# A change to a kernel

A Trainium2 kernel in Tile for eight cores. Each change is traced through the code before it is run; then its result is given, and at the end why.

## The inputs

From the reference program:

~~~python
kernel_name = 'mk_flamingo_gated_d1_seqx_r4_44239e'
~~~

The reference program's inputs, by name, type and shape, before any split over the cores:

~~~text
x: bfloat16 [16, 128, 256]
ctx_1024: bfloat16 [16, 128, 256]
g_xattn: bfloat16 [1]
g_ffn: bfloat16 [1]
L0_ffn_router_w: bfloat16 [256, 8]
L0_ffn_w1: bfloat16 [8, 256, 1024]
L0_ffn_b1: bfloat16 [8, 1024]
L0_ffn_w2: bfloat16 [8, 1024, 256]
L0_ffn_b2: bfloat16 [8, 256]
~~~

## The kernel

This version passes the check below. Lines that stand in the diff are not repeated here, as marked.

~~~python
import numpy as np
import ml_dtypes
import concourse.bass as bass
import concourse.tile as tile
from concourse import libnrt, mybir
BF = mybir.dt.bfloat16
F32 = mybir.dt.float32
U32 = mybir.dt.uint32
I32 = mybir.dt.int32
ACTF = mybir.ActivationFunctionType
ALU = mybir.AluOpType
P = 128
D = 256
S = 128
NB = 2
# ... lines 16 to 22 stand in the diff
def input_shard_spec():
    return {"x": (CORES, None, None), "ctx_1024": (CORES, None, None)}
def _tables():
    heads, hd = 16, 16
    half = hd // 2
    gam = 1.0 - np.exp(np.linspace(np.log(1.0 / 32.0), np.log(1.0 / 512.0), heads))
    base = (np.arange(0, hd, 2, dtype=np.float64) + 0.4 * hd) / (1.4 * hd)
    pos = np.arange(S, dtype=np.float64)
    scale = base[None, :] ** (pos / 512.0)[:, None]
    inv = 1.0 / 10000.0 ** (np.arange(half, dtype=np.float64) / half)
    ang = pos[:, None] * inv[None, :]
    sgn = np.tile(np.array([-1.0, 1.0]), half)
    dec = gam[None, :] ** (pos - 64.0)[:, None]
    out = []
    for down in (True, False):
        sc = 1.0 / scale if down else scale
        dc = 1.0 / dec if down else dec
        cos = np.repeat(np.cos(ang) * sc, 2, axis=-1)
        sin = np.repeat(np.sin(ang) * sc, 2, axis=-1) * sgn[None, :]
        out.append((dc[:, :, None] * cos[:, None, :]).reshape(S, D))
        out.append((dc[:, :, None] * sin[:, None, :]).reshape(S, D))
    return out
def _bf(a):
    return np.ascontiguousarray(a.astype(np.float32)).astype(ml_dtypes.bfloat16)
def _pack(cols):
    off, pos, parts = {}, 0, []
    for k, v in cols.items():
        off[k] = (pos, v.shape[1])
        parts.append(v)
        pos += v.shape[1]
        if pos % 2:
            parts.append(np.zeros((P, 1)))
            pos += 1
    return np.concatenate(parts, axis=1), off
def _consts():
    p = np.arange(P)
    ml = p % 64
    a = {}
    a["ident"] = np.eye(P)
    ev = ((p // 16) % 2 == 0).astype(np.float64)[:, None]
    a["even"] = np.concatenate([ev, 1.0 - ev], axis=1)
    a["causal"] = (ml[:, None] <= np.arange(64)[None, :]).astype(np.float64)
    a["bdiag"] = (p[:, None] // 16 == p[None, :] // 16).astype(np.float64)
    b = {}
    b["tri"] = (p[:, None] < p[None, :]).astype(np.float64) - BIG * np.eye(P)
    b["iota8"] = np.tile(np.arange(E, dtype=np.float64)[None, :], (P, 1))
    return _pack(a), _pack(b)
def kernel(tc, ins, outs):
    nc = tc.nc
    (ca, offa), (cb, offb) = _consts()
    tabs = _tables()
    tk_dram = nc.inline_tensor(_bf(np.concatenate(tabs[0:2], axis=1)), name="rope_k")
    ca = np.concatenate([ca] + tabs[2:4], axis=1)
    ca_dram = nc.inline_tensor(_bf(ca), name="const_a")
# ... lines 77 to 110 stand in the diff
    nc.sync.dma_start(out=xs[:], in_=x.rearrange("b s d -> s b d"))
    tk = sb.tile([P, 2, D], BF, name="tk")
    nc.scalar.dma_start(out=tk[:], in_=tk_dram[:].rearrange("p (a d) -> p a d", a=2))
    gx = sb.tile([P, 2], BF, name="gx")
    cx = sb.tile([P, NB, D], BF, name="cx")
    nc.sync.dma_start(out=cx[:], in_=ctx.rearrange("b s d -> s b d"))
    nc.scalar.dma_start(out=gx[:, 0:1], in_=ins["g_xattn"].rearrange("(o n) -> o n", o=1).to_broadcast([P, 1]))
    cat = sb.tile([P, ca.shape[1]], BF, name="cat")
    tq = cat[:, ca.shape[1] - 2 * D:].rearrange("p (a d) -> p a d", a=2)
    nc.sync.dma_start(out=cat[:], in_=ca_dram[:])
# ... lines 121 to 145 stand in the diff
            return cat[:, o:o + n]
        o, n = offb[k]
        return cbt[:, o:o + n]
    nc.scalar.preload_act_table(ACTF.Gelu)
    ones = sb.tile([P, P], BF, name="ones")
    iotac = sb.tile([P, C], BF, name="iotac")
    dum = sb.tile([P, P], BF, name="dum")
    nc.vector.memset(dum[:], 0.0)
# ... lines 154 to 163 stand in the diff
    tg = sb.tile([P, 2], F32, name="tg")
    nc.scalar.activation(tg[:, 0:1], gx[:, 0:1], ACTF.Tanh)
    bst = sb.tile([P, NB, 6], F32, name="bst")
    mv = sb.tile([P, NB, 2], F32, name="mv")
    rs = sb.tile([P, NB], F32, name="rs")
    ve = sb.tile([P, NB], F32, name="ve")
    rsg = sb.tile([P, NB], F32, name="rsg")
    for b in range(NB):
        nc.vector.bn_stats(bst[:, b, :], xs[:, b, :])
    for b in range(NB):
        nc.vector.bn_aggr(mv[:, b, :], bst[:, b, :])
# ... lines 175 to 181 stand in the diff
    def pairs(ap):
        return ap.rearrange("p (i two) -> p i two", two=2)
    def rope(pr, src, tab, b):
        nc.vector.tensor_tensor(pr[b][:, 0, :], src, tab[:, 0, :], ALU.mult)
        nc.vector.tensor_tensor(pairs(pr[b][:, 1, :]), pairs(src)[:, :, ::-1], pairs(tab[:, 1, :]), ALU.mult)
    kp = [sb.tile([P, 2, D], BF, name=f"kp{b}") for b in range(NB)]
    qp = [sb.tile([P, 2, D], BF, name=f"qp{b}") for b in range(NB)]
    xc = [sb.tile([P, D], BF, name=f"xc{b}") for b in range(NB)]
    for b in range(NB):
        rope(kp, cx[:, b, :], tk, b)
    for b in range(NB):
        nc.vector.tensor_scalar(xc[b][:], xs[:, b, :], mv[:, b, 0:1], rsg[:, b:b + 1], ALU.subtract, ALU.mult)
    for b in range(NB):
        rope(qp, xc[b][:], tq, b)
    kT = sb.tile([P, 4, P], BF, name="kT")
    qT = [sb.tile([P, 2, 2, P], BF, name=f"qT{b}") for b in range(NB)]
    sm = [[sb.tile([P, 4, 64], BF, name=f"sm{b}{r}") for r in range(4)] for b in range(NB)]
    stt = sb.tile([P, 4, P], BF, name="stt")
    x1 = [sb.tile([P, D], BF, name=f"x1_{b}") for b in range(NB)]
    bst2 = sb.tile([P, NB, 6], F32, name="bst2")
    mv2 = sb.tile([P, NB, 2], F32, name="mv2")
    rs2 = sb.tile([P, NB], F32, name="rs2")
    ve2 = sb.tile([P, NB], F32, name="ve2")
    whl = sb.tile([P, 2, 2, E], BF, name="whl")
    with tc.psum_pool(name="psa", bufs=1) as psa:
        def bank(k, w=512):
            return psa.tile([P, w], F32, name=k, tag="s", bufs=4)
        o = [psa.tile([P, D], F32, name=f"o{b}", tag=f"o{b}") for b in range(NB)]
        def tp(k, shape, nm, dt=F32):
            return psa.tile(shape, dt, name=nm, tag=f"tp{k}")
        def turn(dst, pr, c):
            cs = slice(c * P, (c + 1) * P)
            nc.tensor.matmul(dst, lhsT=pr[:, 0, cs], rhs=cv("ident"), start=True, stop=False)
            nc.tensor.matmul(dst, lhsT=pr[:, 1, cs], rhs=cv("ident"), start=False, stop=True)
        spin(bank("wet"), 8)
        tpk = psa.tile([P, 4, P], F32, name="tpk", tag="s", bufs=4)
        for b in range(NB):
            for c in range(2):
                turn(tpk[:, 2 * b + c, :], kp[b], c)
        nc.scalar.copy(kT[:], tpk[:])
        st = psa.tile([P, 4, P], F32, name="st", tag="s", bufs=4)
        for b in range(NB):
            for c in range(2):
                cs = slice(c * P, (c + 1) * P)
                nc.tensor.matmul(st[:, 2 * b + c, :], lhsT=kp[b][0:64, 0, cs], rhs=cx[0:64, b, cs], start=True, stop=False)
                nc.tensor.matmul(st[:, 2 * b + c, :], lhsT=kp[b][0:64, 1, cs], rhs=cx[0:64, b, cs], start=False, stop=True)
        nc.vector.tensor_tensor(stt[:], st[:], cv("bdiag").unsqueeze(1).to_broadcast([P, 4, P]), ALU.mult)
        tpq = [tp(b, [P, 2, P], f"tpq{b}") for b in range(NB)]
        for b in range(NB):
            for c in range(2):
                turn(tpq[b][:, c, :], qp[b], c)
        for b in range(NB):
            nc.tensor.matmul(o[b][:], lhsT=cv("ident"), rhs=xs[:, b, :], start=True, stop=False, skip_group_check=True)
        wm = psa.tile([P, E], F32, name="wm", tag="s", bufs=4)
        for c in range(2):
            nc.tensor.matmul(wm[:], lhsT=ones, rhs=wr[:, c, :], start=(c == 0), stop=(c == 1))
        for par in range(2):
            nc.scalar.activation(qT[0][:, :, par, :], tpq[0][:], ACTF.Copy, scale=ev[:, par:par + 1])
# ... lines 240 to 246 stand in the diff
        nc.scalar.activation(wmm[:], wm[:], ACTF.Copy, scale=1.0 / D)
        nc.scalar.activation(tg[:, 1:2], gx[:, 1:2], ACTF.Tanh)
        spin(bank("wet"), 4)
        sps = [[None] * 4 for _ in range(NB)]
        def score(b, r):
            if b == 1 and r < 2:
                sps[b][r] = tp(r, [P, 4, 64], f"sps{b}{r}")
            else:
                sps[b][r] = psa.tile([P, 4, 64], F32, name=f"sps{b}{r}", tag="s", bufs=4)
            for c in range(2):
                for blk in range(2):
                    nc.tensor.matmul(
                        sps[b][r][64 * blk:64 * blk + 64, 2 * c:2 * c + 2, :],
                        lhsT=kT[32 * r:32 * r + 32, 2 * b + c, 64 * blk:64 * blk + 64],
                        rhs=qT[b][32 * r:32 * r + 32, c, :, 64 * blk:64 * blk + 64],
                        start=True, stop=True)
        def past(b):
            for c in range(2):
                for par in range(2):
                    nc.tensor.matmul(o[b][64:128, c * P:(c + 1) * P], lhsT=qT[b][:, c, par, 64:128], rhs=stt[:, 2 * b + c, :],
                                     start=False, stop=False, skip_group_check=True)
        for r in range(4):
            score(0, r)
        for r in range(2):
            score(1, r)
        past(0)
        past(1)
        for r in range(2, 4):
            score(1, r)
        cau = cv("causal").unsqueeze(1).to_broadcast([P, 4, 64])
        for b, r in ((0, 1), (0, 2), (1, 0), (1, 1), (1, 2)):
            nc.scalar.copy(sm[b][r][:], sps[b][r][:])
        for b, r in ((0, 0), (0, 3)):
            nc.vector.tensor_tensor(sm[b][r][:], sps[b][r][:], cau, ALU.mult)
        nc.gpsimd.tensor_tensor(sm[0][1][:], sm[0][1][:], cau, ALU.mult)
        nc.vector.tensor_tensor(sm[0][2][:], sm[0][2][:], cau, ALU.mult)
        nc.vector.tensor_tensor(sm[1][0][:], sm[1][0][:], cau, ALU.mult)
        nc.vector.tensor_tensor(sm[1][3][:], sps[1][3][:], cau, ALU.mult)
        nc.gpsimd.tensor_tensor(sm[1][1][:, 0:2, :], sm[1][1][:, 0:2, :], cau[:, 0:2, :], ALU.mult)
        nc.vector.tensor_tensor(sm[1][2][:], sm[1][2][:], cau, ALU.mult)
        nc.vector.tensor_tensor(sm[1][1][:, 2:4, :], sm[1][1][:, 2:4, :], cau[:, 2:4, :], ALU.mult)
        def attend(b, rows):
            for r in rows:
                for c in range(2):
                    for par in range(2):
                        h = c * 8 + r * 2 + par
                        for blk in range(2):
                            nc.tensor.matmul(
                                o[b][64 * blk:64 * blk + 64, h * 16:h * 16 + 16],
                                lhsT=sm[b][r][64 * blk:64 * blk + 64, 2 * c + par, :],
                                rhs=cx[64 * blk:64 * blk + 64, b, h * 16:h * 16 + 16],
                                start=False, stop=True, skip_group_check=True)
# ... lines 299 to 305 stand in the diff
        attend(1, (0, 3))
        nc.vector.bn_stats(bst2[:, 0, :], x1[0][:])
        def turn_x1(b):
            xtp[b] = tp(b, [P, 2, P], f"xtp{b}", BF)
            x1T[b] = sb.tile([P, 2, P], BF, name=f"x1T{b}")
            for c in range(2):
                nc.tensor.transpose(xtp[b][:, c, :], x1[b][:, c * P:(c + 1) * P], cv("ident"))
            nc.scalar.copy(x1T[b][:], xtp[b][:])
        attend(1, (2, 1))
        nc.scalar.copy(x1[1][:], o[1][:])
        spin(bank("wet"), 1)
        turn_x1(0)
        spin(bank("wet"), 1, 384)
        nc.vector.bn_aggr(mv2[:, 0, :], bst2[:, 0, :])
        nc.vector.bn_stats(bst2[:, 1, :], x1[1][:])
        turn_x1(1)
# ... lines 322 to 327 stand in the diff
        ngm = sb.tile([P, 1], F32, name="ngm")
        nc.gpsimd.tensor_scalar(ngm[:], mv2[:, 1, 0:1], -1.0, None, ALU.mult)
        nc.gpsimd.tensor_tensor(rs2[:], ve2[:], mhalf[:], ALU.pow)
        xn = [sb.tile([P, D], BF, name=f"xn{b}") for b in range(NB)]
        lg = [tp(0, [P, E], "lg0"), psa.tile([P, E], F32, name="lg1", tag="s", bufs=4)]
        for b in range(NB):
            k = 0
            for c in range(2):
                for hl in range(2):
                    nc.tensor.matmul(lg[b][:], lhsT=x1T[b][:, c, :], rhs=whl[:, hl, c, :], start=(k == 0), stop=(k == 3))
                    k += 1
        ops = [psa.tile([P, D], F32, name=f"ops{b}", tag=f"o{b}") for b in range(NB)]
        for b in range(NB):
            nc.tensor.matmul(ops[b][:], lhsT=cv("ident"), rhs=x1[b][:], start=True, stop=False, skip_group_check=True)
        spin(bank("wet"), 2)
        m8 = sb.tile([P, NB, 8], F32, name="m8")
        i8 = sb.tile([P, NB, 8], U32, name="i8")
# ... lines 345 to 371 stand in the diff
        th = sb.tile([P, NB], F32, name="th")
        nc.scalar.activation(th[:], dl[:], ACTF.Tanh, scale=0.5)
        wt = sb.tile([P, NB, 2], F32, name="wt")
        nc.gpsimd.tensor_scalar(wt[:, :, 0], th[:], 0.5, 0.5, ALU.mult, ALU.add)
        nc.gpsimd.tensor_scalar(wt[:, :, 1], th[:], -0.5, 0.5, ALU.mult, ALU.add)
        nc.gpsimd.tensor_scalar(wt[:], wt[:], tg[:, 1:2], None, ALU.mult)
        d12 = sb.tile([P, NB, 2, E], F32, name="d12")
# ... lines 379 to 502 stand in the diff
            xnT = sb.tile([P, 2, NB * P], BF, name="xnT")
            tx = ring([P, 2, NB * P], "tx", BF)
            for c in range(2):
                for b in range(NB):
                    nc.tensor.transpose(tx[:, c, b * P:(b + 1) * P], xn[b][:, c * P:(c + 1) * P], cv("ident"))
            nc.scalar.copy(xnT[:], tx[:])
            gf = sb.tile([P, NB, E], F32, name="gf")
# ... lines 510 to 561 stand in the diff
~~~

## The check

Each version is built for the chip and then run in the instruction-level simulator with its race detector on. The run must end, and the outputs must be finite and agree with the reference within bounds. A version can fail by a data race, a semaphore race, a deadlock, NaN or inf, wrong values, a read of memory that it has not written, or a refusal by the build. The simulator fills memory that was never written with NaN and refuses most reads of bytes that still belong to an earlier tile. Tile gives a tile its slot at its first write; tiles of one tag take their slots in the order in which the code first writes them, while other ready work may be reordered; a deadlock over slots is found when the kernel is built.

## Change 1, to the kernel above

~~~diff
--- before.py
+++ after.py
@@ -16,7 +16,7 @@
 E = 8
 H = 1024
 HC = 8
-C = 128
+C = 64
 BIG = 256.0
 EPS = 1e-5
 CORES = ("core_a", "core_b", "hbm")
@@ -77,34 +77,42 @@
     cb_dram = nc.inline_tensor(_bf(cb), name="const_b")
     with tc.sbuf_pool(name="sb", bufs=1) as sb:
         fin = [sb.tile([P, D], BF, name=f"fin{b}") for b in range(NB)]
-        with tc.manual_schedule():
-            _compute(tc, sb, ins, fin, offa, offb, ca, cb, tk_dram, ca_dram, cb_dram)
-        _gather(tc, sb, outs[0], fin)
-def _gather(tc, sb, out, fin):
+        every = [sb.tile([P, 8, D], BF, name=f"every{b}") for b in range(NB)]
+        rx = [sb.tile([P, 8, 2 * C], BF, name=f"rx{b}") for b in range(NB)]
+        yr = [sb.tile([P, 8, 2 * C], BF, name=f"yr{b}") for b in range(NB)]
+        crx = sb.tile([1, 8, NB], I32, name="crx")
+        shared = [t[:] for t in (*every, *rx, *yr, crx)]
+        with tc.collective(replica_groups=[list(range(8))], shared_outs=shared, sems=9) as cc:
+            with tc.manual_schedule():
+                _compute(tc, cc, sb, ins, fin, rx, yr, crx, offa, offb, ca, cb, tk_dram, ca_dram, cb_dram)
+            _gather(tc, cc, outs[0], fin, every)
+def _gather(tc, cc, out, fin, every):
     nc = tc.nc
-    every = [sb.tile([P, 8, D], BF, name=f"every{b}") for b in range(NB)]
+    sems = cc.sems[5:9]
     ov = out.rearrange("(r b) s d -> b s r d", r=8)
-    with tc.collective(replica_groups=[list(range(8))], shared_outs=[every[0][:], every[1][:]], sems=4) as cc:
-        for arm in tc.SwitchCoreId([mybir.EngineType.Pool, mybir.EngineType.SP], n=256):
-            me = arm.logical % 8
-            phys = [libnrt.logical_to_physical_core_id(arm.logical - me + r, arm.node_id_4, trn_type="TRN2") for r in range(8)]
-            assert phys[me] == arm.pa.phys
-            mask = [libnrt.get_dma_mask_from_physical(p, phys[0]) for p in phys]
-            if me == 0:
-                cc.wait_entry_barrier(synchronizes=[every[0][:], every[1][:]])
-                for b in range(NB):
-                    nc.sync.dma_start(out=ov[b, :, 0, :], in_=fin[b][:])
-                for k in range(4):
-                    b, rows = k // 2, slice(64 * (k % 2), 64 * (k % 2) + 64)
-                    cc.wait_inc(cc.sems[k], sum(bin(m).count("1") for m in mask[1:]), acquire=[every[b][rows, 1:8, :]])
-                    nc.sync.dma_start(out=ov[b, rows, 1:8, :], in_=every[b][rows, 1:8, :])
-            else:
-                pa = libnrt.PhysicalAddress.from_phys(phys[0], node_id=arm.node_id_4)
-                for k in range(4):
-                    b, rows = k // 2, slice(64 * (k % 2), 64 * (k % 2) + 64)
-                    cc.remote_dma(every[b][rows, me, :], fin[b][rows, :], remote_sem=cc.sems[k], pid=pa.pnc, routing_id=pa.rid,
-                                  dma_engine_mask=mask[me])
-def _compute(tc, sb, ins, fin, offa, offb, ca, cb, tk_dram, ca_dram, cb_dram):
+    for arm in tc.SwitchCoreId([mybir.EngineType.Pool, mybir.EngineType.SP], n=256):
+        me = arm.logical % 8
+        phys = [libnrt.logical_to_physical_core_id(arm.logical - me + r, arm.node_id_4, trn_type="TRN2") for r in range(8)]
+        assert phys[me] == arm.pa.phys
+        mask = [libnrt.get_dma_mask_from_physical(p, phys[0]) for p in phys]
+        full = max(bin(m).count("1") for m in mask)
+        far = [int(bin(m).count("1") < full) for m in mask]
+        if me == 0:
+            for b in range(NB):
+                nc.sync.dma_start(out=ov[b, :, 0, :], in_=fin[b][:])
+            for b in range(NB):
+                for f in (1, 0):
+                    rs_ = [r for r in range(1, 8) if far[r] == f]
+                    lo, hi = rs_[0], rs_[-1] + 1
+                    assert rs_ == list(range(lo, hi))
+                    cc.wait_inc(sems[2 * f + b], sum(bin(mask[r]).count("1") for r in rs_), acquire=[every[b][:, lo:hi, :]])
+                    nc.sync.dma_start(out=ov[b, :, lo:hi, :], in_=every[b][:, lo:hi, :])
+        else:
+            pa = libnrt.PhysicalAddress.from_phys(phys[0], node_id=arm.node_id_4)
+            for b in range(NB):
+                cc.remote_dma(every[b][:, me, :], fin[b][:], remote_sem=sems[2 * far[me] + b], pid=pa.pnc, routing_id=pa.rid,
+                              dma_engine_mask=mask[me])
+def _compute(tc, cc, sb, ins, fin, rx, yr, crx, offa, offb, ca, cb, tk_dram, ca_dram, cb_dram):
     nc = tc.nc
     x, ctx = ins["x"], ins["ctx_1024"]
     xs = sb.tile([P, NB, D], BF, name="xs")
@@ -121,25 +129,18 @@
     wr = sb.tile([P, 2, E], BF, name="wr")
     b1r = sb.tile([P, P], BF, name="b1r")
     cbt = sb.tile([P, cb.shape[1]], BF, name="cbt")
-    b2 = sb.tile([E, D], BF, name="b2")
     nc.vector.memset(b1r[64:128, :], 0.0)
     nc.gpsimd.dma_start(out=wr[:], in_=ins["L0_ffn_router_w"].rearrange("(c p) e -> p c e", p=P))
     nc.gpsimd.dma_start(out=cbt[:], in_=cb_dram[:])
     nc.scalar.dma_start(out=gx[:, 1:2], in_=ins["g_ffn"].rearrange("(o n) -> o n", o=1).to_broadcast([P, 1]))
     nc.gpsimd.dma_start(out=b1r[0:64, :], in_=ins["L0_ffn_b1"].rearrange("e (c p) -> (e c) p", p=P))
-    w1 = [sb.tile([P, 2, H], BF, name=f"w1_{e}") for e in range(E)]
-    w2 = [sb.tile([P, HC, D], BF, name=f"w2_{e}") for e in range(E)]
-    def load1(e):
-        nc.sync.dma_start(out=w1[e][:], in_=ins["L0_ffn_w1"][e].rearrange("(c p) h -> p c h", p=P))
-    def load2(e, parts=1):
-        n = HC // parts
-        for i in range(parts):
-            nc.sync.dma_start(out=w2[e][:, i * n:(i + 1) * n, :], in_=ins["L0_ffn_w2"][e].rearrange("(c p) d -> p c d", p=P)[:, i * n:(i + 1) * n, :])
-    load1(0)
-    for e in range(1, E):
-        load1(e)
-        load2(e - 1)
-    load2(E - 1, 4)
+    nc.gpsimd.dma_start(out=b1r[64:80, :], in_=ins["L0_ffn_b2"].rearrange("e (c p) -> (e c) p", p=P))
+    mine_p = nc.gpsimd.partition_id()
+    mine = nc.sync.partition_id()
+    w1 = sb.tile([P, 2, H], BF, name="w1")
+    w2 = sb.tile([P, HC, D], BF, name="w2")
+    nc.sync.dma_start(out=w1[:], in_=ins["L0_ffn_w1"][bass.ds(mine, 1)].rearrange("o (c p) h -> p (o c) h", p=P))
+    nc.sync.dma_start(out=w2[:], in_=ins["L0_ffn_w2"][bass.ds(mine, 1)].rearrange("o (c p) d -> p (o c) d", p=P))
     def cv(k):
         if k in offa:
             o, n = offa[k]
@@ -154,10 +155,8 @@
     mhalf = sb.tile([P, NB], F32, name="mhalf")
     nc.vector.memset(mhalf[:], -0.5)
     nc.vector.memset(ones[:], 1.0)
-    hbuf, ybuf = [], []
-    for t in range(2):
-        hbuf.append(sb.tile([P, HC, C], BF, name=f"hT{t}"))
-        ybuf.append(sb.tile([P, 2, C], BF, name=f"yT{t}"))
+    hT = [sb.tile([P, HC, 8, C], BF, name=f"hT{b}") for b in range(NB)]
+    yT = [sb.tile([P, 8, 2, C], BF, name=f"yT{b}") for b in range(NB)]
     def spin(bank, n, w=512):
         for _ in range(n):
             nc.tensor.matmul(bank[:, 0:w], lhsT=dum[:], rhs=dum[:, 0:1].to_broadcast([P, w]), start=True, stop=True, skip_group_check=True)
@@ -175,7 +174,6 @@
     nc.vector.tensor_scalar(ve[:], mv[:, :, 1], EPS, None, ALU.add)
     nc.gpsimd.tensor_tensor(rs[:], ve[:], mhalf[:], ALU.pow)
     nc.gpsimd.tensor_tensor(rsg[:], rs[:], tg[:, 0:1].to_broadcast([P, NB]), ALU.mult)
-    nc.gpsimd.dma_start(out=b2[:], in_=ins["L0_ffn_b2"][:, :])
     ev = sb.tile([P, 2], F32, name="ev")
     nc.gpsimd.tensor_copy(ev[:], cv("even"))
     nc.gpsimd.iota(iotac[:], pattern=[[1, C]], base=-int(BIG), channel_multiplier=0, allow_small_or_imprecise_dtypes=True)
@@ -240,7 +238,7 @@
         nc.vector.tensor_scalar(qT[1][:, :, 1, :], tpq[1][:], ev[:, 1:2], None, ALU.mult)
         nc.scalar.activation(qT[1][:, :, 0, :], tpq[1][:], ACTF.Copy, scale=ev[:, 0:1])
         for t in range(2):
-            nc.gpsimd.memset(ybuf[t][:], 0.0)
+            nc.gpsimd.memset(yT[t][:], 0.0)
         b1T = sb.tile([P, P], F32, name="b1T")
         wmm = sb.tile([P, E], F32, name="wmm")
         wcf = sb.tile([P, 2, E], F32, name="wcf")
@@ -299,7 +297,6 @@
         nc.gpsimd.tensor_tensor(wcf[:], wr[:], wmm[:].unsqueeze(1).to_broadcast([P, 2, E]), ALU.subtract)
         nc.gpsimd.tensor_copy(whl[:, 0, :, :], wcf[:])
         nc.gpsimd.tensor_tensor(whl[:, 1, :, :], wcf[:], whl[:, 0, :, :], ALU.subtract)
-        nc.gpsimd.memset(hbuf[(E - 1) % 2][:], 0.0)
         attend(0, (0, 3, 2, 1))
         xtp, x1T = [None] * NB, [None] * NB
         nc.scalar.copy(x1[0][:], o[0][:])
@@ -322,6 +319,9 @@
         b1p = psa.tile([P, P], BF, name="b1p", tag="s", bufs=4)
         nc.tensor.transpose(b1p[:], b1r[:], cv("ident"))
         nc.scalar.copy(b1T[:], b1p[:])
+        bown = sb.tile([P, HC + 2], F32, name="bown")
+        nc.gpsimd.tensor_copy(bown[:, 0:HC], b1T[:, bass.ds(mine_p * HC, HC)])
+        nc.gpsimd.tensor_copy(bown[:, HC:HC + 2], b1T[:, bass.ds(mine_p * 2 + E * HC, 2)])
         spin(bank("wet"), 1)
         nc.vector.bn_aggr(mv2[:, 1, :], bst2[:, 1, :])
         nc.vector.tensor_scalar(ve2[:], mv2[:, :, 1], EPS, None, ALU.add)
@@ -345,27 +345,49 @@
         def top(b):
             nc.vector.max(m8[:, b, :], lg[b][:])
             nc.vector.max_index(i8[:, b, :], m8[:, b, :], lg[b][:])
-        top(0)
-        top(1)
         s12 = sb.tile([P, NB, 2, E], BF, name="s12")
-        nc.vector.tensor_tensor(s12[:], cv("iota8").unsqueeze(1).unsqueeze(1).to_broadcast([P, NB, 2, E]),
-                                i8[:, :, 0:2].unsqueeze(3).to_broadcast([P, NB, 2, E]), ALU.is_equal)
-        rk = tp(1, [P, NB, E], "rk")
+        rk = [tp(1, [P, E], "rk0"), psa.tile([P, E], F32, name="rk1", tag="s", bufs=4)]
+        for b in range(NB):
+            top(b)
+            nc.vector.tensor_tensor(s12[:, b], cv("iota8").unsqueeze(1).to_broadcast([P, 2, E]),
+                                    i8[:, b, 0:2].unsqueeze(2).to_broadcast([P, 2, E]), ALU.is_equal)
+            for k in range(2):
+                nc.tensor.matmul(rk[b][:], lhsT=cv("tri"), rhs=s12[:, b, k, :], start=(k == 0), stop=(k == 1))
+        ct = psa.tile([1, NB, E], F32, name="ct", tag="s", bufs=4)
         for k in range(2):
-            nc.tensor.matmul(rk[:, 0, :], lhsT=cv("tri"), rhs=s12[:, 0, k, :], start=(k == 0), stop=(k == 1))
-        for k in range(2):
-            nc.tensor.matmul(rk[:, 1, :], lhsT=ones, rhs=s12[:, 0, k, :], start=(k == 0), stop=False)
-        for k in range(2):
-            nc.tensor.matmul(rk[:, 1, :], lhsT=cv("tri"), rhs=s12[:, 1, k, :], start=False, stop=(k == 1))
-        ct = psa.tile([1, E], F32, name="ct", tag="s", bufs=4)
-        for k in range(4):
-            nc.tensor.matmul(ct[:], lhsT=ones[:, 0:1], rhs=s12[:, k // 2, k % 2, :], start=(k == 0), stop=(k == 3))
-        rkm = sb.tile([P, NB, E], BF, name="rkm")
+            nc.tensor.matmul(ct[:], lhsT=ones[:, 0:1], rhs=s12[:, :, k, :], start=(k == 0), stop=(k == 1))
         spin(bank("wet"), 2)
         nmr = sb.tile([P, 1], F32, name="nmr")
         nc.gpsimd.tensor_tensor(nmr[:], ngm[:], rs2[:, 1:2], ALU.mult)
         nc.vector.tensor_scalar(xn[0][:], x1[0][:], mv2[:, 0, 0:1], rs2[:, 0:1], ALU.subtract, ALU.mult)
         nc.scalar.activation(xn[1][:], x1[1][:], ACTF.Identity, bias=nmr[:], scale=rs2[:, 1:2])
+        pes, xds = [None] * NB, [None] * NB
+        ctx_ = sb.tile([1, 8, NB], I32, name="ctx_")
+        cni = sb.tile([1, 1], I32, name="cni")
+        cnr = sb.tile([1, NB], I32, name="cnr")
+        def disp(b):
+            pes[b] = sb.tile([P, E, C], BF, name=f"pes{b}")
+            nc.vector.tensor_tensor(pes[b][:], iotac.unsqueeze(1).to_broadcast([P, E, C]),
+                                    rk[b].unsqueeze(2).to_broadcast([P, E, C]), ALU.is_equal)
+            xds[b] = sb.tile([P, E, 2 * C], BF, name=f"xds{b}")
+            for c in range(2):
+                xd = psa.tile([P, E, C], F32, name="xd", tag="s", bufs=4)
+                nc.tensor.matmul(xd[:], lhsT=xn[b][:, c * P:(c + 1) * P], rhs=pes[b][:], start=True, stop=True)
+                dst = xds[b][:, :, c * C:(c + 1) * C]
+                if c == 0:
+                    nc.scalar.activation(dst, xd[:], ACTF.Copy)
+                else:
+                    nc.vector.tensor_copy(dst, xd[:])
+        def a2a(dst, src, k):
+            return cc.remote_dma_broadcast_einops(dst, src, remote_sem=cc.sems[k], rearrange="R p S f -> S p R f")
+        nc.vector.tensor_scalar(ctx_[:].rearrange("o e b -> o b e"), ct[:], 1.0, float(C), ALU.max, ALU.min)
+        nc.vector.reduce_max(cni[:], ct[:].rearrange("o b e -> o (b e)"), axis=mybir.AxisListType.X)
+        incs = [None] * 5
+        incs[4] = a2a(crx[:], ctx_[:], 4)
+        disp(0)
+        incs[0] = a2a(rx[0][:], xds[0][:], 0)
+        disp(1)
+        incs[1] = a2a(rx[1][:], xds[1][:], 1)
         dl = sb.tile([P, NB], F32, name="dl")
         nc.gpsimd.tensor_tensor(dl[:], m8[:, :, 0], m8[:, :, 1], ALU.subtract)
         nc.gpsimd.tensor_tensor(dl[:], dl[:], rs2[:], ALU.mult)
@@ -379,124 +401,80 @@
         nc.gpsimd.tensor_tensor(d12[:], s12[:], wt[:].unsqueeze(3).to_broadcast([P, NB, 2, E]), ALU.mult)
         gt = sb.tile([P, NB, E], BF, name="gt")
         nc.gpsimd.tensor_tensor(gt[:], d12[:, :, 0, :], d12[:, :, 1, :], ALU.add)
-        n_reg, k_reg = {}, {}
+        pesg, pts = [None] * NB, [None] * NB
+        for b in range(NB):
+            pesg[b] = sb.tile([P, E, C], BF, name=f"pesg{b}")
+            nc.gpsimd.tensor_tensor(pesg[b][:], pes[b][:], gt[:, b, :].unsqueeze(2).to_broadcast([P, E, C]), ALU.mult)
+        cc.wait_inc(cc.sems[4], incs[4], acquire=[crx[:]])
+        nc.vector.reduce_max(cnr[:], crx[:].rearrange("o r b -> o b r"), axis=mybir.AxisListType.X)
+        most = nc.alloc_registers("most", engines=[mybir.EngineType.PE, mybir.EngineType.Activation, mybir.EngineType.DVE])
+        s64, s128 = {}, {}
         for eng in (nc.tensor, nc.scalar, nc.vector):
-            k_reg[eng] = {v: eng.alloc_register(f"k{v}") for v in (1, 2, 4, P)}
-            for v, r in k_reg[eng].items():
+            k = {v: eng.alloc_register(f"k{v}") for v in (1, 8, C, 2 * C)}
+            for v, r in k.items():
                 eng.reg_mov(r, v)
-            n_reg[eng] = [eng.alloc_register(f"n{e}") for e in range(E)]
-        def shapes(eng, e, want):
-            k, n = k_reg[eng], n_reg[eng][e]
-            regs = [eng.shape_register(len(want) * e + i) for i in range(len(want))]
+            n = [eng.alloc_register(f"n{b}") for b in range(NB)]
+            eng.load(n, cnr[0:1, :])
+            eng.load([r for r in most if r.engine == eng.engine], cni[0:1, :])
             one = (k[1], k[1])
-            pats = []
-            for w in want:
-                if w == "row":
-                    pats.append([(k[1], n), one, one, one])
-                elif w == "same":
-                    pats.append([(0, n), one, one, one])
-                else:
-                    pats.append([(k[1], n), (k[P], k[w]), one, one])
-            eng.move_shape(regs, pats)
-            return regs
-        pes, xds, pts, gsl, hTs, yTs, ytp, yss = ([None] * E for _ in range(8))
-        reg_pe, reg_act, reg_dve = ([None] * E for _ in range(3))
-        def sel(e, src=rkm):
-            pes[e] = sb.tile([P, NB, C], BF, name="pe", bufs=4)
-            nc.vector.tensor_tensor(pes[e][:], iotac.unsqueeze(1).to_broadcast([P, NB, C]),
-                                    src[:, :, e:e + 1].to_broadcast([P, NB, C]), ALU.is_equal)
-        def disp(e):
-            xd = psa.tile([P, 2, C], F32, name="xd", tag="s", bufs=4) if e == 1 else tp(0, [P, 2, C], "xd")
-            xds[e] = sb.tile([P, 2, C], BF, name="xds", bufs=2)
-            for c in range(2):
-                for b in range(NB):
-                    dst, src = xd[:, c, :], pes[e][:, b, :]
-                    if e > 1:
-                        dst, src = dst.shape_from_register(reg_pe[e][0]), src.shape_from_register(reg_pe[e][0])
-                    nc.tensor.matmul(dst, lhsT=xn[b][:, c * P:(c + 1) * P], rhs=src, start=(b == 0), stop=(b == 1))
-            dst, src = xds[e][:], xd[:]
-            if e > 1:
-                dst, src = dst.shape_from_register(reg_act[e][1]), src.shape_from_register(reg_act[e][1])
-            nc.scalar.activation(dst, src, ACTF.Copy)
-        def turn_sel(e):
-            pg = tp(1, [P, NB * P // 2 + 4], "pg")
-            ptp, gs = pg[:, 0:P].bitcast(BF), pg[:, P:P + 1]
             for b in range(NB):
-                nc.tensor.transpose(ptp[:, b * P:(b + 1) * P], pes[e][:, b, :], cv("ident"))
-            for b in range(NB):
-                nc.tensor.matmul(gs, lhsT=pes[e][:, b, :], rhs=gt[:, b, e:e + 1], start=(b == 0), stop=(b == 1))
-            gsl[e] = sb.tile([P, 1], F32, name="gsl", bufs=3)
-            nc.vector.tensor_copy(gsl[e][:], gs)
-            pts[e] = sb.tile([P, NB * P], BF, name="pts", bufs=3)
-            nc.vector.tensor_scalar(pts[e][:], ptp, gsl[e][:], None, ALU.mult)
-        def mm1(e):
-            row, same = reg_pe[e]
-            hTs[e] = hbuf[e % 2]
-            for half in range(2):
-                hp = psa.tile([P, 4, C], F32, name="hp", tag="s", bufs=4)
-                by_act = e < E - 1
-                for q in range(4):
-                    hc = half * 4 + q
-                    i = e * HC + hc
-                    dst = hp[:, q, :].shape_from_register(row)
-                    if not by_act:
-                        nc.tensor.matmul(dst, lhsT=b1r[:], rhs=cv("ident")[:, i:i + 1].to_broadcast([P, C]).shape_from_register(same), start=True, stop=False)
-                    for c in range(2):
-                        nc.tensor.matmul(dst, lhsT=w1[e][:, c, hc * P:(hc + 1) * P], rhs=xds[e][:, c, :].shape_from_register(row), start=(by_act and c == 0), stop=(c == 1))
-                if by_act:
-                    for q in range(4):
-                        nc.scalar.activation(hTs[e][:, half * 4 + q, :].shape_from_register(reg_act[e][2]), hp[:, q, :].shape_from_register(reg_act[e][2]), ACTF.Gelu, bias=b1T[:, e * HC + half * 4 + q:e * HC + half * 4 + q + 1])
-                    continue
-                nc.scalar.activation(hTs[e][:, half * 4:half * 4 + 4, :].shape_from_register(reg_act[e][0]), hp[:].shape_from_register(reg_act[e][0]), ACTF.Gelu)
-        def mm2(e):
-            row = reg_pe[e][0]
-            y = psa.tile([P, 2, C], F32, name="y", tag="s", bufs=4)
-            for c in range(2):
-                for hc in range(HC):
-                    nc.tensor.matmul(y[:, c, :].shape_from_register(row), lhsT=w2[e][:, hc, c * P:(c + 1) * P], rhs=hTs[e][:, hc, :].shape_from_register(row),
-                                     start=(hc == 0), stop=(hc == HC - 1))
-            yTs[e] = ybuf[e % 2]
-            nc.vector.tensor_copy(yTs[e][:].shape_from_register(reg_dve[e][0]), y[:].shape_from_register(reg_dve[e][0]))
-        def mm2_last(e, lo, hi):
-            if lo == 0:
-                yss[e] = sb.tile([P, D], BF, name="ys", bufs=2)
-                ylast.extend(psa.tile([P, P], F32, name=f"yl{c}", tag="s", bufs=4) for c in range(2))
-            order = [(hc, c) for hc in range(lo, hi) for c in range(2)] if hi < HC else [(hc, c) for c in range(2) for hc in range(lo, hi)]
-            for hc, c in order:
-                nc.tensor.matmul(ylast[c][:], lhsT=hTs[e][:, hc, :], rhs=w2[e][:, hc, c * P:(c + 1) * P], start=(hc == 0), stop=(hc == HC - 1))
-            if hi == HC:
-                nc.vector.tensor_copy(yss[e][:, 0:P], ylast[0][:])
-                nc.scalar.copy(yss[e][:, P:D], ylast[1][:])
-        ylast = []
-        def turn_y(e):
-            ytp = psa.tile([P, D], BF, name="ytp", tag="s", bufs=4)
-            for c in range(2):
-                nc.tensor.transpose(ytp[:, c * P:(c + 1) * P], yTs[e][:, c, :], cv("ident"))
-            yss[e] = sb.tile([P, D], BF, name="ys", bufs=2)
-            nc.vector.tensor_copy(yss[e][:], ytp[:])
-        def comb(e):
-            for b in range(NB):
-                nc.tensor.matmul(ops[b][:], lhsT=pts[e][:, b * P:(b + 1) * P], rhs=yss[e][:], start=False, stop=(e == E - 1), skip_group_check=True)
-        def regs(e):
-            reg_pe[e] = shapes(nc.tensor, e, ("row", "same"))
-            reg_act[e] = shapes(nc.scalar, e, (4, 2, "row"))
-            reg_dve[e] = shapes(nc.vector, e, (2,))
-        cni = sb.tile([1, E + 1], I32, name="cni")
-        sel(0, rk)
-        nc.vector.tensor_copy(rkm[:], rk[:])
-        nc.vector.tensor_scalar(cni[:, 0:E], ct[:], 1.0, float(C), ALU.max, ALU.min)
-        nc.vector.reduce_max(cni[:, E:E + 1], ct[:], axis=mybir.AxisListType.X)
-        sel(1)
-        disp(0)
-        disp(1)
-        most = nc.alloc_registers("most", engines=[mybir.EngineType.PE, mybir.EngineType.Activation, mybir.EngineType.DVE])
-        for eng in (nc.tensor, nc.scalar, nc.vector):
-            eng.load(n_reg[eng] + [r for r in most if r.engine == eng.engine], cni[0:1, :])
+                sr = [eng.shape_register(2 * b + i) for i in range(2)]
+                eng.move_shape(sr, [[(k[1], n[b]), (k[w], k[8]), one, one] for w in (C, 2 * C)])
+                s64[eng, b], s128[eng, b] = sr
         over = nc.snap(most, donate=True, min_val=0, max_val=NB * P)
-        regs(0)
+        def turn_sel(b):
+            ptp = psa.tile([P, 4, P], BF, name="ptp", tag="s", bufs=4)
+            for q in range(4):
+                nc.tensor.transpose(ptp[:, q, :], pesg[b][:, 2 * q:2 * q + 2, :].rearrange("p e c -> p (e c)"), cv("ident"))
+            pts[b] = sb.tile([P, 4, P], BF, name=f"pts{b}")
+            nc.vector.tensor_copy(pts[b][:], ptp[:])
+        yp = [None] * 2
+        def mm1(b, hc):
+            hp = psa.tile([P, 8, C], F32, name="hp", tag="s", bufs=4)
+            for c in range(2):
+                nc.tensor.matmul(hp[:].shape_from_register(s64[nc.tensor, b]), lhsT=w1[:, c, hc * P:(hc + 1) * P],
+                                 rhs=rx[b][:, :, c * C:(c + 1) * C].shape_from_register(s128[nc.tensor, b]), start=(c == 0), stop=(c == 1))
+            sh = s64[nc.scalar, b]
+            nc.scalar.activation(hT[b][:, hc].shape_from_register(sh), hp[:].shape_from_register(sh), ACTF.Gelu, bias=bown[:, hc:hc + 1])
+        def mm2(b, hc):
+            sh = s64[nc.tensor, b]
+            for c in range(2):
+                if hc == 0:
+                    yp[c] = tp(c, [P, 8, C], f"yp{c}")
+                nc.tensor.matmul(yp[c][:].shape_from_register(sh), lhsT=w2[:, hc, c * P:(c + 1) * P], rhs=hT[b][:, hc].shape_from_register(sh),
+                                 start=(hc == 0), stop=(hc == HC - 1))
+            if hc == HC - 1:
+                for c in range(2):
+                    nc.vector.tensor_scalar(yT[b][:, :, c, :].shape_from_register(s128[nc.vector, b]), yp[c][:].shape_from_register(s64[nc.vector, b]),
+                                            bown[:, HC + c:HC + c + 1], None, ALU.add)
+                incs[2 + b] = a2a(yr[b][:], yT[b][:].rearrange("p r c s -> p r (c s)"), 2 + b)
+        def comb(b):
+            cc.wait_inc(cc.sems[2 + b], incs[2 + b], acquire=[yr[b][:]])
+            ytp = psa.tile([P, 4, D], BF, name="ytp", tag="s", bufs=4)
+            yss = sb.tile([P, 4, D], BF, name=f"yss{b}")
+            yv = yr[b][:].rearrange("p (q two) (c s) -> p q c two s", two=2, c=2)
+            for q in range(4):
+                for c in range(2):
+                    nc.tensor.transpose(ytp[:, q, c * P:(c + 1) * P], yv[:, q, c], cv("ident"))
+                if q == 1:
+                    nc.scalar.copy(yss[:, 0:2, :], ytp[:, 0:2, :])
+            nc.vector.tensor_copy(yss[:, 2:4, :], ytp[:, 2:4, :])
+            for q in range(4):
+                nc.tensor.matmul(ops[b][:], lhsT=pts[b][:, q, :], rhs=yss[:, q, :], start=False, stop=(q == 3), skip_group_check=True)
+            if b == 0:
+                nc.scalar.copy(fin[0][:], ops[0][:])
+            else:
+                nc.vector.tensor_copy(fin[1][:], ops[1][:])
         def dense():
             def ring(shape, nm, dt=F32):
                 return psa.tile(shape, dt, name=nm, tag="s", bufs=4)
+            b2 = sb.tile([E, D], BF, name="b2")
+            nc.scalar.dma_start(out=b2[:], in_=ins["L0_ffn_b2"][:, :])
+            gtp = ring([E, NB * P], "gtp", BF)
+            for b in range(NB):
+                nc.tensor.transpose(gtp[:, b * P:(b + 1) * P], gt[:, b, :], cv("ident"))
+            gT = sb.tile([E, NB * P], BF, name="gT")
+            nc.scalar.copy(gT[:], gtp[:])
             for b in range(NB):
                 nc.tensor.matmul(ops[b][:], lhsT=cv("ident"), rhs=x1[b][:], start=True, stop=False, skip_group_check=True)
                 nc.tensor.matmul(ops[b][:], lhsT=gT[:, b * P:(b + 1) * P], rhs=b2[:], start=False, stop=False, skip_group_check=True)
@@ -510,52 +488,38 @@
             nc.vector.tensor_copy(gf[:], gt[:])
             hd = sb.tile([P, HC, NB * P], BF, name="hd")
             for e in range(E):
+                u1 = sb.tile([P, 2, H], BF, name="u1", bufs=2)
+                u2 = sb.tile([P, HC, D], BF, name="u2", bufs=2)
+                nc.scalar.dma_start(out=u1[:], in_=ins["L0_ffn_w1"][e].rearrange("(c p) h -> p c h", p=P))
+                nc.scalar.dma_start(out=u2[:], in_=ins["L0_ffn_w2"][e].rearrange("(c p) d -> p c d", p=P))
                 for hc in range(HC):
                     hq = ring([P, NB * P], "hq")
                     for c in range(2):
-                        nc.tensor.matmul(hq[:], lhsT=w1[e][:, c, hc * P:(hc + 1) * P], rhs=xnT[:, c, :], start=(c == 0), stop=(c == 1))
+                        nc.tensor.matmul(hq[:], lhsT=u1[:, c, hc * P:(hc + 1) * P], rhs=xnT[:, c, :], start=(c == 0), stop=(c == 1))
                     nc.scalar.activation(hd[:, hc, :], hq[:], ACTF.Gelu, bias=b1T[:, e * HC + hc:e * HC + hc + 1])
                 for b in range(NB):
                     yq = ring([P, D], "yq")
                     for hc in range(HC):
-                        nc.tensor.matmul(yq[:], lhsT=hd[:, hc, b * P:(b + 1) * P], rhs=w2[e][:, hc, :], start=(hc == 0), stop=(hc == HC - 1))
+                        nc.tensor.matmul(yq[:], lhsT=hd[:, hc, b * P:(b + 1) * P], rhs=u2[:, hc, :], start=(hc == 0), stop=(hc == HC - 1))
                     yd = sb.tile([P, D], BF, name="yd", bufs=2)
                     nc.vector.tensor_scalar(yd[:], yq[:], gf[:, b, e:e + 1], None, ALU.mult)
                     nc.tensor.matmul(ops[b][:], lhsT=cv("ident"), rhs=yd[:], start=False, stop=(e == E - 1), skip_group_check=True)
             nc.scalar.copy(fin[0][:], ops[0][:])
             nc.vector.tensor_copy(fin[1][:], ops[1][:])
-        for e in range(E + 2):
-            if e + 1 < E:
-                regs(e + 1)
-                if e:
-                    disp(e + 1)
-            if e + 2 < E:
-                sel(e + 2)
-            if e < E:
-                mm1(e)
-            if 2 <= e < E:
-                turn_y(e - 2)
-            if e < E:
-                turn_sel(e)
-            if 1 <= e < E:
-                mm2(e - 1)
-            elif e == E:
-                mm2_last(e - 1, 0, 4)
-                turn_y(e - 2)
-                mm2_last(e - 1, 4, 6)
-                mm2_last(e - 1, 6, HC)
-            if e >= 2:
-                comb(e - 2)
-            if e == 2:
-                gtp = tp(1, [E, NB * P], "gtp", BF)
-                for b in range(NB):
-                    nc.tensor.transpose(gtp[:, b * P:(b + 1) * P], gt[:, b, :], cv("ident"))
-                gT = sb.tile([E, NB * P], BF, name="gT")
-                nc.scalar.copy(gT[:], gtp[:])
-            if e == 3:
-                for b in range(NB):
-                    nc.tensor.matmul(ops[b][:], lhsT=gT[:, b * P:(b + 1) * P], rhs=b2[:], start=False, stop=False, skip_group_check=True)
-        nc.scalar.copy(fin[0][:], ops[0][:])
-        nc.vector.tensor_copy(fin[1][:], ops[1][:])
+        turn_sel(0)
+        turn_sel(1)
+        steps = [(b, hc) for b in range(NB) for hc in range(HC)]
+        lag = 2
+        for i in range(len(steps) + lag):
+            if i < len(steps):
+                if steps[i][1] == 0:
+                    b = steps[i][0]
+                    cc.wait_inc(cc.sems[b], incs[b], acquire=[rx[b][:]])
+                mm1(*steps[i])
+            if i >= lag:
+                mm2(*steps[i - lag])
+            if i == 14:
+                comb(0)
+        comb(1)
         with tc.If(over > C):
             dense()
~~~

### Trace

1. The hunks, in order.
 - `C` goes from 128 to 64.
 - `kernel`/`_gather`: one collective with `sems=9` now encloses compute and gather. Shared tiles are `every`, `rx`, `yr`, `crx`. `wait_entry_barrier` goes, and the gather splits into near and far groups on `cc.sems[5:9]`.
 - Loads: one expert's `w1`, `w2`, chosen by `partition_id`; `b2` goes into `b1r[64:80]`.
 - `hT`, `yT` per batch; `yT` is memset, the `hbuf` memset goes.
 - `bown` is sliced out of `b1T`.
 - Router: `rk` becomes two tiles (tags `tp1` and `s`), `ct` becomes `[1, NB, E]`, `disp` runs per batch, and three all-to-alls go on sems 4, 0, 1.
 - Expert: shape registers `s64`, `s128`; `mm1`, `mm2`, `comb`, with sems 2 and 3 for the return.
 - `dense` streams its own weights through `u1`, `u2`.

2. Selection. `tri` puts -256 on the diagonal, so a chosen token has `rk` = rank - 256 and an unchosen one has `rk` >= 0. `iotac` runs -256 to -193, exact in bf16. Rank 0 matches column 0, rank 63 matches column 63, rank 64 matches nothing. The tensor_tensor has one PSUM input (`rk[b]`), which the Trainium skill's PSUM page allows. Dropped tokens require `over > 64`. `cni` takes the unclamped maximum of `ct`, so `dense()` catches them.

3. Exchange layout. `xds[b]` is `[P, 8, 128]` with destination expert second. "R p S f -> S p R f" puts the slice for S at `rx[b][:, R, :]` on S. All 8 x 128 elements of `xds` are written by two `disp` copies, columns 0:64 and 64:128, so `rx` arrives full. `ctx_` is written through "o e b -> o b e", 16 values clamped to 1..64; `crx[0, r, b]` is then the count from r for this core's expert. `cnr[b]` is the maximum over r, at least 1.

4. Shape registers. `s64` is `[(1,n),(64,8)]`, `s128` is `[(1,n),(128,8)]`. `hp` `[P,8,64]` steps 64; `rx[b][:, :, c*64:..]` steps 128; `hT[b][:, hc]` steps 64; `yT[b][:, :, c, :]` steps 128; `yp` steps 64. Each use names the matching register. With n=40, columns 40..63 of `hp`, `hT` and `yp` are neither written nor read. `yT` is sent whole; `nc.gpsimd.memset(yT[t][:], 0.0)` fills the rest beforehand. No unwritten byte travels.

5. Biases. `b1r[64:128]` is zeroed, then the DMA writes rows 64 to 79: (e c), two per expert. After the transpose, column 64 + 2e + c holds `b2`. `mine_p * 2 + E * HC` starts there; `mine_p * HC` covers 8 columns of `b1`. The last core: 56..63 and 78..79, inside 128. GpSimd reads only SBUF here. `b2` is now added once in `mm2` per row and weighted by the gate, replacing `gT` x `b2`; `dense` keeps its own.

6. Do the PSUM slots of tag `s` jam? Near the router the first writes are `lg1`, wet, `rk1`, `ct`, wet, xd(0,0), xd(0,1), xd(1,0), xd(1,1). `rk1` lives until `pes[1]` in `disp(1)`, later on VectorE than the copy of xd(0,1). If slots rotated strictly, xd(0,1) would need the slot of `rk1` and the engines would wait in a circle. Tile allocates from a pool of freed slots, however. `lg1` ends at `top(1)`, `ct` at the `cni` reduce, wet at its matmuls, all earlier in program order. One slot held by `rk1` leaves three for wet and the two xd tiles. No cycle arises under free-pool allocation.

7. Tags `tp0`, `tp1`: `yp0` follows `lg0`, whose last reads are in `top(0)`; `yp1` follows `rk0`, last read by `disp(0)`. For batch 1, `mm2(1,0)` at i=10 needs both released by the tensor_scalars emitted at i=9. Those precede it. Banks: four `s`, two `o`, two `tp`, eight in all; `hp`, `yp` and `ytp` are each exactly 2 KiB.

8. Main loop. i=0 waits sems[0], `mm1(0,0)`; i=2 begins `mm2(0,0)`; i=8 waits sems[1]; i=9 runs `mm2(0,7)` and sends `yr[0]`; i=14 runs `comb(0)`; i=17 ends batch 1 and sends sem 3; then `comb(1)`. Can cores wait on each other? Both forward sends and the counts are issued before any wait; the `yr[0]` send needs only forward data. Each wait is on something every peer issues earlier, so no circle between cores. Every exchange has its own semaphore, so no increment can satisfy another's wait.

9. Combining. `pesg` column block q holds experts 2q, 2q+1, 64 slots each; its transpose has rows (two s). `yv[:, q, c]` is `[P, 2, 64]`, transposed into rows (two s), columns d. Rows agree in `comb`. Is the unmerged `[P, 2, 64]` operand of `nc.tensor.transpose` acceptable? Its step between halves is 128, so it cannot be flattened, while `turn_sel` flattens its own. An engine operand may have several free dims; how the builder checks this call is not shown. Row 0 of each bank is read by `scalar.copy` after q=1 while later transposes write the same bank; Tile serializes same-bank access of two engines within a tensor.

10. Gather. Sender index `2 * far[me] + b` matches the receiver's `2 * f + b`, and the count sums the masks of that group, r from 1 to 7. Contiguity is asserted at build; an empty group would raise on `rs_[0]`. The mask values are left out. Cores differing in mask width is what the flag was built for, but it cannot be confirmed here.

11. The lost entry barrier. Previously rank 0, which sent nothing, waited on it explicitly, while senders called `remote_dma` with no explicit wait. Now every core sends in the collective before the gather. Rank 0 reaches the gather only after receiving from all peers, and peers send to `every` only after receiving rank 0's `crx`, `rx` and `yr`. `every` has no earlier use, so nothing local conflicts. Whether the first broadcast waits for entry is up to the collective; the printed senders relied on the same.

12. `dense` under If: restarts `ops` with `start=True`, allocates `b2`, `gT`, `u1`, `u2` itself and rewrites `fin` afterwards. Weights now come from DRAM per expert, so the missing local experts do no harm.

13. Weighing: layouts, counts, slots and semaphores close. Open risks are the builder's view of the three-dimensional transpose input, the mask groups, and the entry wait. The riskiest new access is the full send of `yT` after partial writes, closed by its memset. The forecast is that the version passes.

Verdict before the run: it passes the check (chance of passing: 68 in 100).

### Result

The version was refused by the build.

~~~text
AssertionError: matmul: the stationary operand (lhsT) lowers to [[1024, 128], [128, 2], [1, 64]], which must be a [K, M] pattern with exactly one free dimension (got 3 dims including the partition dim); slice or rearrange lhsT so its free dims merge (the compiler back end: "RHS AP can only have one free dimension")
~~~

## Trying a fix

Step 9 asked about this operand: `yv[:, q, c]` is `lhsT`, with `[1024, 128]` as partitions, `[128, 2]` as sources and `[1, 64]` as slots. A packed copy per `c` makes the source step 64, so both merge; other printed `lhsT` operands have one free dimension, and the exchange stays.

~~~diff
--- before.py
+++ after.py
@@ -453,8 +453,10 @@
             ytp = psa.tile([P, 4, D], BF, name="ytp", tag="s", bufs=4)
             yss = sb.tile([P, 4, D], BF, name=f"yss{b}")
-            yv = yr[b][:].rearrange("p (q two) (c s) -> p q c two s", two=2, c=2)
+            ym = sb.tile([P, 2, 8, C], BF, name=f"ym{b}")
+            for c in range(2):
+                nc.vector.tensor_copy(ym[:, c, :, :], yr[b][:, :, c * C:(c + 1) * C])
             for q in range(4):
                 for c in range(2):
-                    nc.tensor.transpose(ytp[:, q, c * P:(c + 1) * P], yv[:, q, c], cv("ident"))
+                    nc.tensor.transpose(ytp[:, q, c * P:(c + 1) * P], ym[:, c, 2 * q:2 * q + 2, :].rearrange("p r s -> p (r s)"), cv("ident"))
                 if q == 1:
                     nc.scalar.copy(yss[:, 0:2, :], ytp[:, 0:2, :])
~~~

Each transpose now reads 128 adjacent elements, rows still (two s), as `pts` expects. The copies read `yr[b]` after its `wait_inc`, so the count orders them. Two `ym` tiles add 4 KiB per partition, less than the dropped expert weights freed. No PSUM slot is added. The remaining risk is a second fault hidden by this refusal: the slots of tag `s`, the mask groups of the gather, or the removed entry barrier. Chance of passing: 66 in 100.

The patched version was refused by the build.

~~~text
ValueError: tc.If if_I-706: instruction I-2810 in arm block tile_context_88_test_kernel_if_I-706_false executes on engine SP, but the condition value is only available on Activation, DVE, PE — engines without the condition value skip the If's arms entirely, so this work would never execute and anything synchronizing with it would deadlock at the join. Make the condition value available on SP (e.g. values_load(..., engines=...) or alloc_registers(..., engines=...) that include it), or move this work out of the If.
~~~

### A second try, on top of the first

The run shows the first fault is gone: the transpose operand is accepted, and a refusal it hid now shows. The message places `I-2810`, on SP, in the `_false` arm of `if_I-706`, whose condition exists only on Activation, DVE and PE, as in `most`. `tc.If(over > C)` is the printed If on those engines. Its arm issues nothing on `nc.sync`, and no Else is printed, so SP work in the false arm is likely padding at the join. Change 1 gave `dense` the DMAs for `b2`, `u1` and `u2`; the passing kernel had none there, so their completion counts are the likely need. SP must receive the same `cni` value in its own register. Moving the loads out would undo the streaming of expert weights.

~~~diff
--- before.py
+++ after.py
@@ -408,5 +408,5 @@
         cc.wait_inc(cc.sems[4], incs[4], acquire=[crx[:]])
         nc.vector.reduce_max(cnr[:], crx[:].rearrange("o r b -> o b r"), axis=mybir.AxisListType.X)
-        most = nc.alloc_registers("most", engines=[mybir.EngineType.PE, mybir.EngineType.Activation, mybir.EngineType.DVE])
+        most = nc.alloc_registers("most", engines=[mybir.EngineType.PE, mybir.EngineType.Activation, mybir.EngineType.DVE, mybir.EngineType.SP])
         s64, s128 = {}, {}
         for eng in (nc.tensor, nc.scalar, nc.vector):
@@ -422,4 +422,5 @@
                 eng.move_shape(sr, [[(k[1], n[b]), (k[w], k[8]), one, one] for w in (C, 2 * C)])
                 s64[eng, b], s128[eng, b] = sr
+        nc.sync.load([r for r in most if r.engine == nc.sync.engine], cni[0:1, :])
         over = nc.snap(most, donate=True, min_val=0, max_val=NB * P)
         def turn_sel(b):
~~~

SP now loads the same maximum that the other three engines load, after VectorE writes `cni`, and takes the same arm. The weight loads on SP come earlier and the gather's stores later, so the new wait closes no circle. One register on SP is added. The remaining risk is that another engine also lacks the condition, or that a race or slot fault in the exchanges was hidden by both refusals. Chance of passing: 66 in 100.

The patched version passed the check.

The passing run confirms that the packed copies and the condition on SP suffice together; the patched version was not run on a chip. The patch cures both faults for the check. It does not show that padding for the DMAs in `dense` put work on SP, which the second try called likely. It gives up reading the received data in place and SP's independence from `cni`. The second message also offers another mend, moving the work out of the If, which was not run.

## Why change 1 failed

The first deciding rule comes from the message: a stationary operand must have exactly one free dimension, and a transpose's data is one. Before the change the transposes took slices such as `yTs[e][:, c, :]`.

The second rule comes from the second message: an engine with work in either arm of an If needs the condition value. Earlier, `dense` held no DMA, and the same three engines sufficed.

On a chip. The build refuses this version, so no program exists and nothing reaches a chip.

The trace in hindsight. Step 9 went wrong. It found the place, asked whether the unmerged `[P, 2, 64]` operand is acceptable, and computed that it "cannot be flattened", then let it go with "An engine operand may have several free dims". That treats all operands alike, without checking that a transpose's data is the stationary operand.

The printed code gave a strong hint: `turn_sel` explicitly flattens with `.rearrange("p e c -> p (e c)")`, while patterns with several free dims, such as `rx[b]` in `mm1`, are moving operands. Step 13 still listed this transpose first among the open risks, yet forecast a pass.

Step 12 missed the second fault. It saw that `dense` allocates and loads its own weights, but did not ask which engines hold the condition now that DMAs stand under the If. The patched version adds SP to `most`.

Step 8 is also inaccurate: "i=0 waits sems[0]" reads `cc.wait_inc` as an executed wait. By default it executes nothing; later accesses to the buffers in `acquire=` wait. Its conclusion that the cores form no circle does not suffer. Step 9's "Row 0 of each bank" is a smaller slip: the `scalar.copy` reads `ytp[:, 0:2, :]`, half of the one bank that `ytp` fills.

To carry over. When a change transposes or multiplies from a rearranged view, write out the [step, count] pairs of the operand used as `lhsT`, the data of a TensorE transpose included, and check that its free dims merge into one. When it puts new work under an If, DMAs included, check also that every engine with work in either arm holds the condition value.
